# A change to a kernel

A Trainium2 kernel in raw Bass. Each change is traced through the code before it is run; then its result is given, and at the end why.

## The inputs

From the reference program:

~~~python
kernel_name = 'mk_decoder_preln_d1_seqx_r2_4d5424'
~~~

The reference program's inputs, by name, type and shape:

~~~text
x: float32 [4, 1024, 512]
ctx_1024: float32 [4, 64, 512]
L0_attn_W_qkv: float32 [512, 3072]
L0_attn_W_out: float32 [1024, 512]
L0_xattn_Wq: float32 [512, 512]
L0_xattn_Wk: float32 [512, 512]
L0_xattn_Wv: float32 [512, 512]
L0_xattn_Wo: float32 [512, 512]
L0_xattn_bo: float32 [512]
L0_xattn_Wbeta: float32 [16, 512]
L0_xattn_bbeta: float32 [16]
L0_xattn_Walpha: float32 [16, 512]
L0_xattn_balpha: float32 [16]
L0_xattn_gq: float32 [32]
L0_xattn_bq: float32 [32]
L0_xattn_gk: float32 [32]
L0_xattn_bk: float32 [32]
L0_ffn_router_w: float32 [512, 8]
L0_ffn_router_b: float32 [8]
L0_ffn_we_gate: float32 [8, 512, 512]
L0_ffn_we_up: float32 [8, 512, 512]
L0_ffn_we_down: float32 [8, 512, 512]
~~~

## The kernel

This version passes the check below. Parts that the changes do not touch are left out, as marked.

~~~python
from contextlib import ExitStack
import concourse.bass as bass
from concourse import mybir
import numpy as np
F32 = mybir.dt.float32
F32R = mybir.dt.float32r
BF16 = mybir.dt.bfloat16
I32 = mybir.dt.int32
U32 = mybir.dt.uint32
ALU = mybir.AluOpType
ACT = mybir.ActivationFunctionType
AXX = mybir.AxisListType.X
P = 128
B, T, D = 4, 1024, 512
TOK = B * T
NT = TOK // P
ET = D // P
H, HD = 16, 64
SCALE = HD ** -0.5
assert SCALE == 0.125
GH = 4
G = H // GH
QT = T // P
GW = 3 * GH * HD
WCOLS = ET * GW
XH, XD = 16, 32
TC = 64
CT = B * TC // P
NE = 8
BLK = 256
REG = TOK + BLK
NBLK = (2 * TOK) // BLK + NE - 1
NTAB = NBLK + 3
EPS = 1e-5
EPS_NORM = 1e-12
HW = D + 4
C_TOK, C_TOP, C_GAP = D, D + 1, D + 2
CREDIT = 2
MASKED = -1e30
def program(nc, io):
    dram = {}
    def scratch(name, shape, dt):
        dram[name] = nc.dram_tensor("scr_" + name, shape, dt).ap()
        return dram[name]
# ... lines 45 to 51 stand in the diff
    scratch("hs", (NE * REG + BLK, HW), F32)
    with ExitStack() as keep:
        scan = {
            "k2": keep.enter_context(nc.sbuf_tensor("scan_k", [P, TC, XD], F32)),
# ... lines 56 to 63 stand in the diff
            "tab": keep.enter_context(nc.sbuf_tensor("tab", [P, 4, NTAB], I32)),
        }
        memory_phase(nc, io, dram, route)
        expert_phase(nc, io, dram, route)
class Room:
# ... lines 69 to 77 left out
    def sb(self, name, shape, dt=F32):
        return self.ctx.enter_context(self.nc.sbuf_tensor(self.name + name, shape, dt))
    def ps(self, name, shape, dt=F32):
        return self.ctx.enter_context(self.nc.psum_tensor(self.name + name, shape, dt))
    def sem(self, name):
        self.sems.append(self.nc.alloc_semaphore(self.name + name))
        return self.sems[-1]
def wait_alone(eng, sem, value, counter):
    eng.wait_ge(sem, value)
    eng.sem_inc(counter, 1)
class Chain:
    def __init__(self, eng, sem, base=0, counter=None):
        self.eng, self.sem, self.base, self.n, self.counter = eng, sem, base, 0, counter
    def do(self, ins):
        ins.then_inc(self.sem, 1)
        self.n += 1
        return self.n
    def sync(self):
        if self.counter is None:
            self.eng.wait_ge(self.sem, self.base + self.n)
        else:
            wait_alone(self.eng, self.sem, self.base + self.n, self.counter)
# ... lines 100 to 110 stand in the diff
        rstd = rm.sb("rstd", [P, 2])
        eps = rm.sb("eps", [P, 1])
# ... lines 113 to 119 stand in the diff
        bk = rm.sb("bk", [P, XD])
        ident = rm.sb("ident", [P, P])
        kx = rm.sb("kx", [P, D])
        sq = rm.sb("sq", [P, D])
        kn = rm.sb("kn", [P, CT, D])
        vn = rm.sb("vn", [P, CT, D])
# ... lines 126 to 131 stand in the diff
        pG = rm.ps("pG", [P, 512])
        pX = [rm.ps(f"pX{i}", [P, 512]) for i in range(2)]
# ... lines 134 to 148 stand in the diff
        s_tr = rm.sem("tr")
        s_trc = rm.sem("trc")
        s_mm = rm.sem("mm")
        s_v = rm.sem("v")
        s_sq = rm.sem("sq")
        s_dve = rm.sem("dve")
        s_kn = rm.sem("kn")
# ... lines 156 to 251 stand in the diff
                for r in range(2):
                    act.wait_ge(s_rt, 2 * c + r + 1)
                    act.activation(st[:, 2 + 2 * r, :], st[:, 1 + 2 * r, :], ACT.Sqrt).then_inc(s_rs, 1)
# ... lines 255 to 274 stand in the diff
                    mm = pe.transpose(pT[c][:, e * P:(e + 1) * P], ctx[:, c, e * P:(e + 1) * P], ident[:, :])
                mm.then_inc(s_tr, 1)
            for c in range(CT):
                pe.wait_ge(s_trc, c + 1)
                if c:
# ... lines 280 to 320 stand in the diff
            def per_head(x):
                return x.unsqueeze(2).broadcast_to([P, XH, XD])
            def per_dim(x):
                return x[:, :].unsqueeze(1).broadcast_to([P, XH, XD])
            for c in range(CT):
# ... lines 326 to 342 left out
                dve.tensor_reduce(st[:, 3, :], heads(sq[:, :]), AXX, ALU.add).then_inc(s_rt, 1)
# ... lines 344 to 346 left out
                dve.tensor_tensor(heads(kn[:, c, :]), heads(kx[:, :]), per_head(st[:, 5, :]),
                                  ALU.mult).then_inc(s_kn, 1)
                dve.wait_ge(s_kn, c + 1)
            for c in range(CT):
# ... lines 351 to 368 stand in the diff
        kl = rm.sb("kl", [P, 2, T], F32R)
        v2 = rm.sb("v2", [P, 2, QT, GH, 2, HD], F32R)
        pb = [rm.sb(f"pb{i}", [P, T // (1 + i)]) for i in range(2)]
# ... lines 372 to 377 left out
        ident = rm.sb("ident", [P, P])
        identb = rm.sb("identb", [P, P], BF16)
        maskb = rm.sb("maskb", [P, P], BF16)
        M = rm.sb("M", [P, XD // 2, XD])
        sp1 = rm.sb("sp1", [P, XD // 2, XD])
        coef = rm.sb("coef", [P, XD // 2])
        S = [rm.ps(f"S{i}", [P, T // (1 + i)]) for i in range(2)]
        PT = [rm.ps(f"PT{i}", [P, 512]) for i in range(2)]
        O = rm.ps("O", [P, 512])
# ... lines 387 to 393 left out
        s_high = rm.sem("high")
        s_wlow = rm.sem("wlow")
        s_xlow = rm.sem("xlow")
        s_zfull = rm.sem("zfull")
        s_zfree = rm.sem("zfree")
        s_rm = rm.sem("rm")
        s_radd = rm.sem("radd")
        s_rhi = rm.sem("rhi")
        s_rot = rm.sem("rot")
# ... lines 403 to 410 left out
        s_pv = rm.sem("pv")
        s_otmp = rm.sem("otmp")
# ... lines 413 to 418 stand in the diff
        NPAIR = U // 2
        ORDER = (7, 0, 6, 1, 5, 2, 4, 3)
        PAIRS = (3, 0, 2, 1)
        TURN = (5, 6, 9, 10)
# ... lines 423 to 456 left out
                    [(i, 1) for i, j in ends(q_steps(u - 3), 4) if j == 3])
        def sums_turn(u):
# ... lines 459 to 464 stand in the diff
            if b is not None:
                zorder.append(("s", b, 0))
# ... lines 467 to 469 left out
        def zbank(z):
            return Z[zi[z] % 2]
        def splits(u):
            n, w = u // GU, u % GU
            out = []
            if n + 1 < NG:
                if w == 2:
                    out.append(("wv", n + 1))
                if w == 7:
                    out.append(("wq", 2 * n + 2))
                if n % G == G - 1 and 8 <= w < 8 + ET:
                    out.append(("x", n // G + 1, w - 8))
# ... lines 482 to 488 stand in the diff
        wcount, xcount = {}, {}
        for p in pieces:
            if p[0] == "x":
                xcount[p] = len(xcount) + 1
# ... lines 493 to 501 left out
        def x_rows(z):
            return (z[1] // (G * GH // 2)) if z[0] == "q" else z[1] // G
        block = rm.ctx.enter_context(nc.Block())
        @block.sync
        def _(sp):
# ... lines 507 to 509 left out
            def stack(hg):
# ... lines 511 to 514 left out
                for r in range(4):
                    sp.dma_start(qs[r * 32:r * 32 + 32, sl, :].bitcast(F32),
                                 rot[sl * 32:sl * 32 + 32, r, :].bitcast(F32)).then_inc(s_stack[sl], 16)
                    for dup in range(2):
                        p0 = dup * 64 + (r % 2) * 32
# ... lines 520 to 522 left out
            def store(k):
# ... lines 524 to 526 left out
                sp.wait_ge(s_ofree, k + 1)
# ... lines 528 to 530 left out
            def store_sums(b):
                sp.wait_ge(s_zfree, zi[("s", b, 0)] + 1)
# ... lines 533 to 540 stand in the diff
                if u % (2 * QT) in (0, QT + 2) and 0 < u < U - QT:
# ... lines 542 to 550 stand in the diff
            gp.wait_ge(s_pool, 1)
            gp.memset(scl[64:P, :], 1.0).then_inc(s_pool, 1)
# ... lines 553 to 555 left out
            def load(k):
                p = pieces[k]
                if k >= 2:
                    q = pieces[k - 2]
                    if q[0] == "x":
                        gp.wait_ge(s_xlow, xcount[q])
# ... lines 562 to 567 stand in the diff
                else:
                    src = io["wv"][p[1] % G]
                gp.dma_start(raw[:, k % 2, :], src).then_inc(s_load[k % 2], 16)
            def low(p):
                k = pidx[p]
                if p[0] != "x":
                    hi, lo = target(p)
                    gp.wait_ge(s_high, k + 1)
                    gp.tensor_tensor(lo, raw[:, k % 2, :], hi.bitcast(F32), ALU.subtract).then_inc(s_wlow, 1)
                if k + 2 < len(pieces):
                    load(k + 2)
            load(0)
            load(1)
            gp.wait_ge(s_pool, 4)
            gp.affine_select(out=identb[:, :], in_=identb[:, :], compare_op=ALU.not_equal, fill=1.0,
# ... lines 583 to 611 stand in the diff
                w = XD // 2
                while w:
                    ch.step(gp.tensor_tensor(sp1[:, :, 0:w], sp1[:, :, 0:w], sp1[:, :, w:2 * w], ALU.add))
# ... lines 615 to 623 left out
            for u in range(U):
                for i, j in ends(q_steps(u - 1), 4):
                    if j % 2:
                        rope_add(i, j // 2)
                for i, c in rope_turn(u):
# ... lines 629 to 634 stand in the diff
                gp.dma_start(dram["mem"][:, :, a * half:(a + 1) * half, :].rearrange("b h i j -> (b h) (i j)"),
                             M[a * 64:(a + 1) * 64, :, :].rearrange("p i j -> p (i j)")).then_inc(s_mem, 16)
            gp.wait_ge(s_mem, 32)
        @block.tensor
        def _(pe):
# ... lines 640 to 643 left out
                pe.matmul(out, lhs(0), rhs(1), start=False, stop=False)
                return pe.matmul(out, lhs(1), rhs(0), start=False, stop=stop)
# ... lines 646 to 654 stand in the diff
                if e == 0:
                    z_ready(("q", i, j))
                mm = split_mm(zbank(("q", i, j))[:, :], lambda k: wq[:, k, e, a * P:(a + 1) * P],
                              lambda k: xT[:, k, e, c * 512:(c + 1) * 512], e == 0, e == ET - 1)
                if e == ET - 1:
                    mm.then_inc(s_zfull, 1)
            def project_v(n, k):
# ... lines 662 to 665 left out
                mm = split_mm(zbank(("v", n, j))[:, tt * 256:(tt + 1) * 256],
# ... lines 667 to 697 left out
            def values(k):
# ... lines 699 to 703 left out
                if k % (GU // 2) == 0:
                    pe.wait_ge(s_zfree, zi[("v", n, 3)] + 1)
                nk = 2 * PAIRS[j] + 2
                for part, ready in ((0, s_pthi), (1, s_ptlo)):
                    pe.wait_ge(ready, done)
                    for kt in range(nk):
                        c0 = P if kt == nk - 1 else 0
                        mm = pe.matmul(O[:, c0:2 * P], v2[:, n % 2, kt, h, :, :].rearrange("p a d -> p (a d)"),
# ... lines 712 to 717 stand in the diff
                q, v = q_steps(u), v_steps(u)
                if q:
                    half = (q[1] + q[2] + 1) // 2
                    for k in range(half, q[2]) if late else range(q[1], half):
                        project(q[0], k)
                if v:
                    half = (v[1] + v[2] + 1) // 2
# ... lines 725 to 733 left out
            for u in range(U + 6):
# ... lines 735 to 737 left out
                if b is not None:
# ... lines 739 to 749 stand in the diff
            act.wait_ge(s_pool, 2)
            act.wait_ge(s_const, 48)
            act.activation(cos[:, :], cos[:, :], ACT.Copy, scale=scl[:, 0:1]).then_inc(s_tab, 1)
            act.activation(sin[:, :], sin[:, :], ACT.Copy, scale=scl[:, 0:1]).then_inc(s_tab, 1)
            def high(p):
                k = pidx[p]
                hi, lo = target(p)
                act.wait_ge(s_load[k % 2], 16 * (k // 2 + 1))
                if p[0] == "x" and p[1]:
                    act.wait_ge(s_zfull, zi[("q", p[1] * G * GH // 2 - 1, 3)] + 1)
                if p[0] == "wq" and p[1]:
                    act.wait_ge(s_zfull, zi[("q", p[1] - 1, 3)] + 1)
                if p[0] == "wv" and p[1]:
                    act.wait_ge(s_zfull, zi[("v", p[1] - 1, 3)] + 1)
                act.activation(hi, raw[:, k % 2, :], ACT.Copy).then_inc(s_high, 1)
            def rope_high(i, c):
                act.wait_ge(s_radd, 4 * i + 2 * c + 2)
                if i:
# ... lines 768 to 774 stand in the diff
                if n >= 2 and j == 0:
                    act.wait_ge(s_pv, (n - 1) * GU // 2)
                act.activation(v2[:, n % 2, 2 * j:2 * j + 2, :, 0, :],
                               zbank(("v", n, j))[:, :].rearrange("p (t h d) -> p t h d", t=2, h=GH),
                               ACT.Copy).then_inc(s_vhi, 1)
            def exps(u):
# ... lines 781 to 783 left out
                cols = (tile_of(u) + 1) * P
                b, col = u // (GU * G), u % (GU * G) // QT * QT + tile_of(u)
                act.activation(pb[u % 2][:, 0:cols], S[u % 2][:, 0:cols], ACT.Exp,
                               bias=nmax[:, u % GU:u % GU + 1], scale=1.0,
                               accum_out=rsum[:, b % 2, col:col + 1]).then_inc(s_exp, 1)
            def part_high(u):
# ... lines 790 to 792 left out
                for s in range(uses[u % QT]):
                    m = min(4, qt + 1 - 4 * s)
                    act.wait_ge(s_ptfull, k + s + 1)
                    act.activation(pt[u % 2][:, 0, 4 * s:4 * s + m, (qt % 2) * P:(qt % 2 + 1) * P],
                                   PT[(k + s) % 2][:, 0:m * P].rearrange("p (k q) -> p k q", k=m),
                                   ACT.Copy).then_inc(s_pthi, 1)
# ... lines 799 to 809 stand in the diff
                if values_turn(u - 1) is not None:
# ... lines 811 to 822 left out
        def _(dve):
            dve.wait_ge(s_tab, 2)
            def x_low(p):
                k = pidx[p]
                hi, lo = target(p)
                dve.wait_ge(s_high, k + 1)
                dve.tensor_tensor(lo, raw[:, k % 2, :], hi.bitcast(F32), ALU.subtract).then_inc(s_xlow, 1)
            def rope_mult(i, j):
                c, a = j // 2, j % 2
                z = ("q", i, j)
                first, second = (cos, sin) if a == 0 else (sin, cos)
                cols = slice(c * 512, (c + 1) * 512)
# ... lines 835 to 842 stand in the diff
                                  zbank(("v", n, j))[:, :].rearrange("p (t h d) -> p t h d", t=2, h=GH),
                                  v2[:, n % 2, 2 * j:2 * j + 2, :, 0, :].bitcast(F32),
                                  ALU.subtract).then_inc(s_zfree, 1)
            def rowmax(u):
                cols = (tile_of(u) + 1) * P
# ... lines 848 to 850 left out
            def part_low(u):
                qt, k = tile_of(u), pt_index(u)
                q = slice((qt % 2) * P, (qt % 2 + 1) * P)
                for s in range(uses[u % QT]):
                    m = min(4, qt + 1 - 4 * s)
                    dve.wait_ge(s_pthi, k + s + 1)
                    dve.tensor_tensor(pt[u % 2][:, 1, 4 * s:4 * s + m, q],
                                      PT[(k + s) % 2][:, 0:m * P].rearrange("p (k q) -> p k q", k=m),
                                      pt[u % 2][:, 0, 4 * s:4 * s + m, q].bitcast(F32),
                                      ALU.subtract).then_inc(s_ptlo, 1)
            def sums(b):
                dve.wait_ge(s_zfull, zi[("s", b, 0)] + 1)
                if b:
                    dve.wait_ge(s_rst, 16 * G * b)
                dve.reciprocal(rT[:, :], zbank(("s", b, 0))[:, 0:P]).then_inc(s_zfree, 1)
            def out_add(k):
                dve.wait_ge(s_otmp, k + 1)
# ... lines 868 to 875 stand in the diff
                v_low(0, j)
            for u in range(U + 6):
                if u < U:
# ... lines 879 to 884 stand in the diff
                    sums(sums_turn(u))
# ... lines 886 to 921 left out
        ident = rm.sb("ident", [P, P])
        zero = rm.sb("zero", [P, BLK // P, HW])
        eps = rm.sb("eps", [P, 1])
# ... lines 925 to 934 left out
        mv = rm.sb("mv", [P, 2, 2])
        sd = rm.sb("sd", [P, 2])
        rs = rm.sb("rs", [P, 2])
# ... lines 938 to 957 left out
        pT = [rm.ps(f"T{i}", [P, 512]) for i in range(2)]
# ... lines 959 to 1036 left out
            def load(r, j):
                t = r * QT + j
                wait_alone(sp, s["ahi"], t - 1 + CR, s["any"])
                wait_alone(sp, s["alo"], t - 1 + CR, s["any"])
                wait_alone(sp, s["x2"], t - 1 + CR, s["any"])
                a = dram["attT"][bass.ds(t, 1), :, :].rearrange("o p (f t) -> p (o f) t", t=P)
                sp.dma_start(att[:, j % 2, :, :], a).then_inc(s[f"attl{j % 2}"], 16)
                d = dram["rinv"].rearrange("h b q p -> h (b q) p")[:, bass.ds(t, 1), :]
                d = d.rearrange("(f a) o p -> a (o f) p", a=2)
                for a in range(2):
                    sp.dma_start(rb[a * 64:(a + 1) * 64, j % 2, :, :],
                                 d[a].partition_broadcast(64)).then_inc(s[f"attl{j % 2}"], 16)
                sp.dma_start(x[:, j % 2, :], io["x"][bass.ds(t * P, P), :]).then_inc(s[f"xl{j % 2}"], 16)
            def step(r, i):
                if i == LAG and here(r, QT):
                    wait_alone(sp, s["mwp"], 4 * (r + 1) + CR, s["any"])
                    load_memory(r + 1)
                if here(r, i + 2):
                    load(r, i + 2)
                if here(r, i - 2):
                    t = r * QT + i - 2
                    wait_alone(sp, s["x3"], t + 1 + CR, s["any"])
                    sp.dma_start(io["out"][bass.ds(t * P, P), :], x3[:, i % 2, :]).then_inc(s[f"st3{i % 2}"], 16)
# ... lines 1060 to 1100 left out
            def step(r, i):
                t = r * QT + i
                if here(r, i):
                    gp.wait_ge(s["x2"], t + 1 + CR)
                    if after(r, i, 4):
                        gp.wait_ge(s["x3"], t - 3 + CR)
                    gp.tensor_tensor(x2b[:, i % 4, :], x2[:, i % 2, :], bo[:, :], ALU.add).then_inc(s["x2b"], 1)
                if here(r, i - 1):
                    j = i - 1
                    gp.wait_ge(s["hrs"], t)
                    if after(r, j, 2):
                        gp.wait_ge(s["T"], turned("q", r, j - 2))
                    gp.tensor_tensor(qn[:, j % 2, :].rearrange("p (h j) -> p h j", h=XH),
                                     qc[:, j % 2, :].rearrange("p (h j) -> p h j", h=XH),
                                     hs3[:, j % 2, :].unsqueeze(2).broadcast_to([P, XH, XD]),
                                     ALU.mult).then_inc(s["qn"], 1)
                if here(r, i + 2):
                    att_scale(r, i + 2)
                if here(r, i - 4):
                    j = i - 4
                    wait_alone(gp, s["pos"], t - 4 + 1 + CR, s["any"])
                    for k in range(2):
                        gp.indirect_dma_start(dram["hs"][:, :],
                                              bass.IndirectOffsetOnAxis(ap=pi[:, j % QT, k:k + 1], axis=0),
                                              hn[:, j % QT, :], None).then_inc(s[f"sc{j % 4}"], 16)
                    if after(r, j, 2):
                        gp.wait_ge(s[f"sc{(j - 2) % 4}"], 32 * (r * QT // 4 + (j - 2) // 4 + 1))
                        gp.sem_inc(s["scd"], 1)
# ... lines 1129 to 1136 left out
            pe.sem_inc(s["T"], CR)
# ... lines 1138 to 1437 left out
def expert_phase(nc, io, dram, route):
    with Room(nc, "e_") as rm:
        WM = ET * D
        RT = BLK // P
        raw = rm.sb("raw", [P, 3, WM])
        w = rm.sb("w", [P, 3, 2, WM], F32R)
        rows = rm.sb("rows", [P, RT, HW])
# ... lines 1445 to 1455 left out
        ident = rm.sb("ident", [P, P])
        part = rm.sb("part", [P, 1], I32)
        partf = rm.sb("partf", [P, 1])
        same = rm.sb("same", [P, NTAB])
        first = rm.sb("first", [P, NTAB])
        source = rm.sb("source", [P, 3, NTAB], I32)
        ix = rm.sb("ix", [P, 3], I32)
        pT, pG, pU, pY = ([rm.ps(f"{n}{i}", [P, 512]) for i in range(2)] for n in "TGUY")
# ... lines 1464 to 1487 left out
            gp.tensor_copy(partf[:, :], part[:, :]).then_inc(s["part"], 1)
# ... lines 1489 to 1702 left out
    wqk = [rows(np.concatenate([two(q, i), two(k, i)], axis=2).reshape(D, 2 * P)) for i in range(H // 2)]
# ... lines 1704 to 1707 left out
    rot = np.tile(angles.T, (GH, 1))
# ... lines 1709 to 1724 left out
    io = {n[3:]: nc.dram_tensor(n, x.shape, mybir.dt.from_np(x.dtype), kind="ExternalInput").ap()
          for n, x in arrays.items()}
# ... lines 1727 to 1730 left out
~~~

## The check

Each version is built for the chip and then run in the instruction-level simulator with its race detector on. The run must end, and the outputs must be finite and agree with the reference within bounds. A version can fail by a data race, a semaphore race, a deadlock, NaN or inf, wrong values, a read of memory that it has not written, or a refusal by the build. The simulator fills memory that was never written with NaN and refuses most reads of bytes that still belong to an earlier tile.

## Change 1, to the kernel above

~~~diff
--- before.py
+++ after.py
@@ -45,7 +45,7 @@
     scratch("xnT", (B, D, T), F32)
     scratch("kc", (B * TC, D), F32)
     scratch("vc", (B * TC, D), F32)
-    scratch("ba", (B * TC, 2 * XH), F32)
+    scratch("ba", (2 * XH, B * TC), F32)
     scratch("mem", (B, XH, XD, XD), F32)
     scratch("attT", (NT, P, 8 * P), F32)
     scratch("rinv", (H, B, QT, P), F32)
@@ -56,8 +56,13 @@
             "v2": keep.enter_context(nc.sbuf_tensor("scan_v", [P, TC, XD // 2], F32)),
             "ab": keep.enter_context(nc.sbuf_tensor("scan_ab", [P, 2, TC], F32)),
         }
-        context_phase(nc, io, dram, scan)
-        attention_phase(nc, io, dram, scan)
+        early = {
+            "xT": keep.enter_context(nc.sbuf_tensor("early_xT", [P, 2, ET, T], F32R)),
+            "wq": keep.enter_context(nc.sbuf_tensor("early_wq", [P, 2, ET, 2 * P], F32R)),
+            "wv": keep.enter_context(nc.sbuf_tensor("early_wv", [P, 2, ET, GH * HD], F32R)),
+        }
+        context_phase(nc, io, dram, scan, early)
+        attention_phase(nc, io, dram, scan, early)
     with ExitStack() as keep:
         route = {
             "expert": keep.enter_context(nc.sbuf_tensor("expert", [P, NTAB], F32)),
@@ -100,11 +105,12 @@
     def step(self, ins):
         self.do(ins)
         self.sync()
-def context_phase(nc, io, dram, scan):
+def context_phase(nc, io, dram, scan, early):
     with Room(nc, "c_") as rm:
-        xt = rm.sb("xt", [P, 2, 4, D])
+        xT, wq, wv = early["xT"], early["wq"], early["wv"]
+        xt = rm.sb("xt", [P, QT, D])
         xn = rm.sb("xn", [P, 2, D])
-        xs = rm.sb("xs", [P, 2, ET, T // 2])
+        raw = rm.sb("raw", [P, 2, T])
         bst = rm.sb("bst", [P, 6])
         mv = rm.sb("mv", [P, 2, 2])
         sd = rm.sb("sd", [P, 2])
@@ -113,7 +119,7 @@
         ctx = rm.sb("ctx", [P, CT, D])
         ctxT = rm.sb("ctxT", [P, ET, CT * P])
         wk = rm.sb("wk", [P, ET, D])
-        wv = rm.sb("wv", [P, ET, D])
+        wvc = rm.sb("wvc", [P, ET, D])
         wg = rm.sb("wg", [P, ET, 2 * XH])
         gb = rm.sb("gb", [P, 2 * XH])
         gk = rm.sb("gk", [P, XD])
@@ -126,6 +132,7 @@
         st = rm.sb("st", [P, 6, XH])
         gt = rm.sb("gt", [P, CT, 2 * XH])
         gt2 = rm.sb("gt2", [P, CT, 2 * XH])
+        gT = rm.sb("gT", [2 * XH, CT * P])
         pT = [rm.ps(f"pT{i}", [P, 512]) for i in range(2)]
         pK = rm.ps("pK", [P, 512])
         pV = rm.ps("pV", [P, 512])
@@ -134,15 +141,17 @@
         s_any = rm.sem("any")
         s_eps = rm.sem("eps")
         s_x = [rm.sem(f"x{i}") for i in range(2)]
+        s_raw = [rm.sem(f"raw{i}") for i in range(2)]
+        s_whi = rm.sem("whi")
+        s_wlo = rm.sem("wlo")
         s_bn = rm.sem("bn")
         s_mv = rm.sem("mv")
         s_sd = rm.sem("sd")
         s_rstd = rm.sem("rstd")
         s_xn = rm.sem("xn")
         s_xt = rm.sem("xt")
-        s_xs = rm.sem("xs")
-        s_xst = [rm.sem(f"xst{i}") for i in range(2)]
-        s_xfree = rm.sem("xfree")
+        s_xhi = rm.sem("xhi")
+        s_xlo = rm.sem("xlo")
         s_id = rm.sem("id")
         s_in = rm.sem("in")
         s_pk = rm.sem("pk")
@@ -156,96 +165,68 @@
         s_g1 = rm.sem("g1")
         s_g2 = rm.sem("g2")
         s_g3 = rm.sem("g3")
+        s_gT = rm.sem("gT")
+        s_gc = rm.sem("gc")
         s_rt = rm.sem("rt")
         s_rs = rm.sem("rs")
         s_out = rm.sem("out")
-        s_scan = rm.sem("scan")
         n_in = 16 * 7
         block = rm.ctx.enter_context(nc.Block())
         @block.sync
         def _(sp):
             sp.dma_start(ident[:, :], io["ident"]).then_inc(s_id, 16)
+            for half in range(2):
+                rows = io["x"][half * T // 2:(half + 1) * T // 2, :]
+                sp.dma_start(xt[:, half * 4:half * 4 + 4, :], rows.rearrange("(j p) d -> p j d", p=P)
+                             ).then_inc(s_x[half], 16)
             sp.dma_start(ctx[:, :, :], io["ctx"].rearrange("(t p) d -> p t d", p=P)).then_inc(s_in, 16)
-            for dst, src in ((wk, "wkT"), (wv, "wvT"), (wg, "wgT")):
+            for dst, src in ((wk, "wkT"), (wvc, "wvT"), (wg, "wgT")):
                 sp.dma_start(dst[:, :, :], io[src].rearrange("(e p) n -> p e n", p=P)).then_inc(s_in, 16)
             sp.dma_start(gb[:, :], io["gbias"].partition_broadcast(P)).then_inc(s_in, 16)
             sp.dma_start(gk[:, :], io["gk"].partition_broadcast(P)).then_inc(s_in, 16)
             sp.dma_start(bk[:, :], io["bk"].partition_broadcast(P)).then_inc(s_in, 16)
-            sp.wait_ge(s_kn, CT)
-            sp.wait_ge(s_v, CT)
-            sp.wait_ge(s_g3, CT)
             for c in range(CT):
                 rows = slice(c * P, (c + 1) * P)
+                sp.wait_ge(s_v, c + 1)
+                sp.dma_start(dram["vc"][rows, :], vn[:, c, :]).then_inc(s_out, 16)
+                sp.wait_ge(s_kn, c + 1)
                 sp.dma_start(dram["kc"][rows, :], kn[:, c, :]).then_inc(s_out, 16)
-                sp.dma_start(dram["vc"][rows, :], vn[:, c, :]).then_inc(s_out, 16)
-                sp.dma_start(dram["ba"][rows, :], gt[:, c, :]).then_inc(s_out, 16)
-            sp.wait_ge(s_out, 16 * 3 * CT)
-            n = 0
-            for half in range(2):
-                for b in range(B):
-                    p0 = half * B * XH + b * XH
-                    dst = slice(p0, p0 + XH)
-                    rows = slice(b * TC, (b + 1) * TC)
-                    sp.dma_start(scan["k2"][dst, :, :],
-                                 dram["kc"][rows, :].rearrange("t (h j) -> h t j", h=XH)).then_inc(s_scan, 16)
-                    v = dram["vc"][rows, :].rearrange("t (h a i) -> h a t i", h=XH, a=2)
-                    sp.dma_start(scan["v2"][dst, :, :], v[:, half]).then_inc(s_scan, 16)
-                    for a in range(2):
-                        sp.dma_start(scan["ab"][dst, a, :],
-                                     dram["ba"][rows, a * XH:(a + 1) * XH].rearrange("t h -> h t"),
-                                     allow_slow_non_contiguous=True).then_inc(s_scan, 16)
-                    n += 4
-            sp.wait_ge(s_scan, 16 * n)
+            sp.wait_ge(s_gc, CT)
+            sp.dma_start(dram["ba"][:, :], gT[:, :]).then_inc(s_out, 16)
+            sp.wait_ge(s_out, 16 * (2 * CT + 1))
         @block.gpsimd
         def _(gp):
             gp.memset(eps[:, :], EPS).then_inc(s_eps, 1)
-            def load(b, half):
-                rows = io["x"][bass.ds(b * T + half * T // 2, T // 2), :]
-                gp.dma_start(xt[:, half, :, :], rows.rearrange("(j p) d -> p j d", p=P)).then_inc(s_x[half], 16)
-            def batch(b, more):
-                for half in range(2):
-                    wait_alone(gp, s_xs, b * QT + 4 * half + 4 + CREDIT, s_any)
-                    dst = dram["xnT"][bass.ds(b, 1), :, half * T // 2:(half + 1) * T // 2]
-                    gp.dma_start(dst.rearrange("o (e p) t -> p (o e) t", p=P), xs[:, half, :, :]
-                                 ).then_inc(s_xst[half], 16)
-                    if more:
-                        load(b + 1, half)
-                if more:
-                    for half in range(2):
-                        gp.wait_ge(s_xst[half], 16 * (b + 1))
-                        gp.sem_inc(s_xfree, 1)
-            for half in range(2):
-                load(0, half)
-            with gp.Fori(0, B - 1) as b:
-                batch(b, True)
-            batch(B - 1, False)
-            for half in range(2):
-                gp.wait_ge(s_xst[half], 16 * B)
+            gp.dma_start(raw[:, 0, :], io["wqk"][0]).then_inc(s_raw[0], 16)
+            gp.dma_start(raw[:, 1, :], io["wv"][0]).then_inc(s_raw[1], 16)
+            for i, w in enumerate((wq, wv)):
+                gp.wait_ge(s_whi, i + 1)
+                gp.tensor_tensor(w[:, 1, :, :].rearrange("p e n -> p (e n)"), raw[:, i, :],
+                                 w[:, 0, :, :].rearrange("p e n -> p (e n)").bitcast(F32),
+                                 ALU.subtract).then_inc(s_wlo, 1)
         @block.scalar
         def _(act):
-            def norm_batch(b):
-                def ln_scale(t):
-                    act.wait_ge(s_mv, b * QT + t + 1)
-                    act.activation(sd[:, t % 2:t % 2 + 1], mv[:, t % 2, 1:2], ACT.Sqrt, bias=eps[:, 0:1],
-                                   scale=1.0).then_inc(s_sd, 1)
-                ln_scale(0)
-                for t in range(QT):
-                    if t + 1 < QT:
-                        ln_scale(t + 1)
-                    if t % 4 == 0:
-                        act.wait_ge(s_xfree, 2 * b + t // 4 - 1 + CREDIT)
-                    act.wait_ge(s_xt, b * QT + t + 1)
-                    act.activation(xs[:, t // 4, :, (t % 4) * P:(t % 4 + 1) * P],
-                                   pX[t % 2][:, :].rearrange("p (e t) -> p e t", e=ET), ACT.Copy).then_inc(s_xs, 1)
-            act.sem_inc(s_xs, CREDIT)
-            act.sem_inc(s_xfree, CREDIT)
+            def ln_scale(t):
+                act.wait_ge(s_mv, t + 1)
+                act.activation(sd[:, t % 2:t % 2 + 1], mv[:, t % 2, 1:2], ACT.Sqrt, bias=eps[:, 0:1],
+                               scale=1.0).then_inc(s_sd, 1)
             act.wait_ge(s_eps, 1)
-            norm_batch(0)
+            ln_scale(0)
+            for t in range(QT):
+                if t + 1 < QT:
+                    ln_scale(t + 1)
+                act.wait_ge(s_xt, t + 1)
+                act.activation(xT[:, 0, :, t * P:(t + 1) * P],
+                               pX[t % 2][:, :].rearrange("p (e t) -> p e t", e=ET), ACT.Copy).then_inc(s_xhi, 1)
             act.wait_ge(s_in, n_in)
             for c in range(CT):
                 act.wait_ge(s_tr, c + 1)
                 act.activation(ctxT[:, :, c * P:(c + 1) * P], pT[c][:, :].rearrange("p (e t) -> p e t", e=ET),
                                ACT.Copy).then_inc(s_trc, 1)
+            for i, w in enumerate((wq, wv)):
+                act.wait_ge(s_raw[i], 16)
+                act.activation(w[:, 0, :, :].rearrange("p e n -> p (e n)"), raw[:, i, :],
+                               ACT.Copy).then_inc(s_whi, 1)
             for c in range(CT):
                 act.wait_ge(s_mm, 3 * c + 2)
                 act.activation(vn[:, c, :], pV[:, :], ACT.Copy).then_inc(s_v, 1)
@@ -255,20 +236,20 @@
             for c in range(CT):
                 act.wait_ge(s_g1, c + 1)
                 act.activation(gt2[:, c, :], gt[:, c, :], ACT.Exp, scale=-1.0).then_inc(s_g2, 1)
-            with act.Fori(1, B) as b:
-                norm_batch(b)
+            for c in range(CT):
+                act.wait_ge(s_gT, c + 1)
+                act.activation(gT[:, c * P:(c + 1) * P], pT[c][0:2 * XH, 0:P], ACT.Copy).then_inc(s_gc, 1)
         @block.tensor
         def _(pe):
-            def norm_batch(b):
-                for t in range(QT):
-                    pe.wait_ge(s_xn, b * QT + t + 1)
-                    pe.wait_ge(s_xs, b * QT + t - 2 + 1 + CREDIT)
-                    for e in range(ET):
-                        mm = pe.transpose(pX[t % 2][:, e * P:(e + 1) * P], xn[:, t % 2, e * P:(e + 1) * P],
-                                          ident[:, :])
-                    mm.then_inc(s_xt, 1)
             pe.wait_ge(s_id, 16)
-            norm_batch(0)
+            for t in range(QT):
+                pe.wait_ge(s_xn, t + 1)
+                if t >= 2:
+                    pe.wait_ge(s_xlo, t - 1)
+                for e in range(ET):
+                    mm = pe.transpose(pX[t % 2][:, e * P:(e + 1) * P], xn[:, t % 2, e * P:(e + 1) * P],
+                                      ident[:, :])
+                mm.then_inc(s_xt, 1)
             pe.wait_ge(s_in, n_in)
             for c in range(CT):
                 for e in range(ET):
@@ -280,41 +261,46 @@
                     pe.wait_ge(s_pk, c)
                     pe.wait_ge(s_g1, c)
                     pe.wait_ge(s_v, c)
-                for out, w, n in ((pK, wk, D), (pV, wv, D), (pG, wg, 2 * XH)):
+                for out, w, n in ((pK, wk, D), (pV, wvc, D), (pG, wg, 2 * XH)):
                     for e in range(ET):
                         mm = pe.matmul(out[:, 0:n], ctxT[:, e, c * P:(c + 1) * P], w[:, e, :],
                                        start=e == 0, stop=e == ET - 1)
                     mm.then_inc(s_mm, 1)
-            with pe.Fori(1, B) as b:
-                norm_batch(b)
+            for c in range(CT):
+                pe.wait_ge(s_g3, c + 1)
+                pe.wait_ge(s_trc, c + 1)
+                pe.transpose(pT[c][0:2 * XH, 0:P], gt[:, c, :], ident[:, :]).then_inc(s_gT, 1)
         @block.vector
         def _(dve):
             ch = Chain(dve, s_dve)
-            def norm_batch(b):
-                def stats(t):
-                    i = b * QT + t
-                    if t % 4 == 0:
-                        dve.wait_ge(s_x[t // 4], 16 * (b + 1))
-                    dve.bn_stats(bst[:, :], xt[:, t // 4, t % 4, :]).then_inc(s_bn, 1)
-                    wait_alone(dve, s_bn, i + 1, s_any)
-                    dve.bn_aggr(mv[:, t % 2, :], bst[:, :]).then_inc(s_mv, 1)
-                    dve.wait_ge(s_mv, i + 1)
-                def normalise(t):
-                    i = b * QT + t
-                    dve.wait_ge(s_sd, i + 1)
-                    dve.reciprocal(rstd[:, t % 2:t % 2 + 1], sd[:, t % 2:t % 2 + 1]).then_inc(s_rstd, 1)
-                    dve.wait_ge(s_rstd, i + 1)
-                    if t >= 2:
-                        dve.wait_ge(s_xt, i - 1)
-                    dve.tensor_scalar(xn[:, t % 2, :], xt[:, t // 4, t % 4, :], mv[:, t % 2, 0:1],
-                                      rstd[:, t % 2:t % 2 + 1], ALU.subtract, ALU.mult).then_inc(s_xn, 1)
-                stats(0)
-                for t in range(QT):
-                    if t + 1 < QT:
-                        stats(t + 1)
-                    normalise(t)
-                dve.wait_ge(s_xt, (b + 1) * QT)
-            norm_batch(0)
+            def stats(t):
+                dve.wait_ge(s_x[t // 4], 16)
+                dve.bn_stats(bst[:, :], xt[:, t, :]).then_inc(s_bn, 1)
+                dve.wait_ge(s_bn, t + 1)
+                dve.bn_aggr(mv[:, t % 2, :], bst[:, :]).then_inc(s_mv, 1)
+                dve.wait_ge(s_mv, t + 1)
+            def normalise(t):
+                dve.wait_ge(s_sd, t + 1)
+                dve.reciprocal(rstd[:, t % 2:t % 2 + 1], sd[:, t % 2:t % 2 + 1]).then_inc(s_rstd, 1)
+                dve.wait_ge(s_rstd, t + 1)
+                if t >= 2:
+                    dve.wait_ge(s_xt, t - 1)
+                dve.tensor_scalar(xn[:, t % 2, :], xt[:, t, :], mv[:, t % 2, 0:1],
+                                  rstd[:, t % 2:t % 2 + 1], ALU.subtract, ALU.mult).then_inc(s_xn, 1)
+            def low(t):
+                dve.wait_ge(s_xhi, t + 1)
+                cols = slice(t * P, (t + 1) * P)
+                dve.tensor_tensor(xT[:, 1, :, cols], pX[t % 2][:, :].rearrange("p (e t) -> p e t", e=ET),
+                                  xT[:, 0, :, cols].bitcast(F32), ALU.subtract).then_inc(s_xlo, 1)
+            stats(0)
+            for t in range(QT):
+                if t + 1 < QT:
+                    stats(t + 1)
+                normalise(t)
+                if t:
+                    low(t - 1)
+            low(QT - 1)
+            dve.wait_ge(s_xn, QT)
             dve.wait_ge(s_in, n_in)
             def heads(x):
                 return x.rearrange("p (h j) -> p h j", h=XH)
@@ -351,18 +337,20 @@
                 dve.wait_ge(s_g2, c + 1)
                 ch.step(dve.tensor_scalar(gt2[:, c, :], gt2[:, c, :], 1.0, None, ALU.add))
                 dve.reciprocal(gt[:, c, :], gt2[:, c, :]).then_inc(s_g3, 1)
-            with dve.Fori(1, B) as b:
-                norm_batch(b)
-def attention_phase(nc, io, dram, scan):
+def attention_phase(nc, io, dram, scan, early):
     with Room(nc, "a_") as rm:
-        wq = rm.sb("wq", [P, 2, ET, 2 * P], F32R)
-        wv = rm.sb("wv", [P, 2, ET, GH * HD], F32R)
-        xT = rm.sb("xT", [P, 2, ET, T], F32R)
+        wq, wv, xT = early["wq"], early["wv"], early["xT"]
         raw = rm.sb("raw", [P, 2, T])
         cos = rm.sb("cos", [P, T])
         sin = rm.sb("sin", [P, T])
         scl = rm.sb("scl", [P, 1])
-        tmp = rm.sb("tmp", [P, 2, 4, 512])
+        tmp = rm.sb("tmp", [P, 2, 2, 512])
+        part = rm.sb("part", [P, 2, 512])
+        xt = rm.sb("xt", [P, D])
+        xs = rm.sb("xs", [P, D])
+        bst = rm.sb("bst", [P, 6])
+        mv = rm.sb("mv", [P, 2])
+        nw = rm.sb("nw", [P, 5])
         rot = rm.sb("rot", [P, 4, T], F32R)
         qs = rm.sb("qs", [P, 2, T], F32R)
         kh = rm.sb("kh", [P, 2, T], F32R)
@@ -413,6 +401,15 @@
         s_ofree = rm.sem("ofree")
         s_ost = [rm.sem(f"ost{i}") for i in range(4)]
         s_rst = rm.sem("rst")
+        s_scan = rm.sem("scan")
+        s_x = rm.sem("x")
+        s_bn = rm.sem("bn")
+        s_mv = rm.sem("mv")
+        s_rstd = rm.sem("rstd")
+        s_xn = rm.sem("xn")
+        s_xt = rm.sem("xt")
+        s_xs = rm.sem("xs")
+        s_xst = rm.sem("xst")
         NG = B * G
         U = NG * GH * QT
         GU = GH * QT
@@ -459,6 +456,14 @@
             if u >= GU * G and u % (GU * G) == 4:
                 return u // (GU * G) - 1
             return None
+        def values_done(u):
+            return sum(max(0, (u - 1 - d) // QT + 1) for d in TURN)
+        TILES = (3, 15, 27, 39, 51, 63, 75, 87)
+        def tile_in(u, lag):
+            b, w = (u - lag) // (GU * G), (u - lag) % (GU * G)
+            if u >= lag and w in TILES and b + 1 < B:
+                return b * QT + TILES.index(w)
+            return None
         zorder = [("q", 0, j) for j in range(4)] + [("v", 0, j) for j in range(4)]
         for u in range(-4, U + 6):
             b = sums_turn(u)
@@ -482,7 +487,7 @@
                 if w == 23:
                     out.append(("wq", 2 * n + 3))
             return out
-        pieces = [("x", 0, e) for e in range(ET)] + [("wq", 0), ("wv", 0), ("wq", 1)]
+        pieces = [("wq", 1)]
         for u in range(U):
             pieces += splits(u)
         pidx = {p: k for k, p in enumerate(pieces)}
@@ -533,8 +538,25 @@
                 for g in range(G):
                     sp.dma_start(dram["rinv"][g * GH:(g + 1) * GH, b:b + 1, :, :].rearrange("h o q p -> h (o q) p"),
                                  rT[g * GH * QT:(g + 1) * GH * QT, :]).then_inc(s_rst, 16)
+            def store_tile(m):
+                b, t = m // QT + 1, m % QT
+                sp.wait_ge(s_xs, 2 * m + 2)
+                sp.dma_start(dram["xnT"][b:b + 1, :, t * P:(t + 1) * P].rearrange("o (e p) t -> p (o e) t", p=P),
+                             xs[:, :].rearrange("p (e t) -> p e t", e=ET)).then_inc(s_xst, 16)
             stack(0)
             stack(1)
+            for half in range(2):
+                for b in range(B):
+                    p0 = half * B * XH + b * XH
+                    dst = slice(p0, p0 + XH)
+                    rows = slice(b * TC, (b + 1) * TC)
+                    sp.dma_start(scan["k2"][dst, :, :],
+                                 dram["kc"][rows, :].rearrange("t (h j) -> h t j", h=XH)).then_inc(s_scan, 16)
+                    v = dram["vc"][rows, :].rearrange("t (h a i) -> h a t i", h=XH, a=2)
+                    sp.dma_start(scan["v2"][dst, :, :], v[:, half]).then_inc(s_scan, 16)
+                    for a in range(2):
+                        sp.dma_start(scan["ab"][dst, a, :], dram["ba"][a * XH:(a + 1) * XH, rows]
+                                     ).then_inc(s_scan, 16)
             for u in range(U + 6):
                 if values_turn(u - 1) is not None:
                     store(values_turn(u - 1))
@@ -542,9 +564,12 @@
                     stack(u // QT + 1)
                 if sums_turn(u - 1) is not None:
                     store_sums(sums_turn(u - 1))
+                if tile_in(u, 10) is not None:
+                    store_tile(tile_in(u, 10))
             sp.wait_ge(s_rst, 16 * G * B)
             for i in range(4):
                 sp.wait_ge(s_ost[i], 16 * NPAIR // 4)
+            sp.wait_ge(s_xst, 16 * QT * (B - 1))
         @block.gpsimd
         def _(gp):
             gp.memset(scl[0:64, :], SCALE).then_inc(s_pool, 1)
@@ -562,6 +587,7 @@
                     else:
                         gp.wait_ge(s_wlow, wcount[q])
                 if p[0] == "x":
+                    gp.wait_ge(s_xst, 16 * QT * p[1])
                     src = dram["xnT"][p[1], p[2] * P:(p[2] + 1) * P, :]
                 elif p[0] == "wq":
                     src = io["wqk"][pair_of(p[1])]
@@ -583,29 +609,44 @@
                              base=0, pattern=[[-1, P]], channel_multiplier=1).then_inc(s_pool, 1)
             gp.affine_select(out=maskb[:, :], in_=maskb[:, :], compare_op=ALU.is_ge, fill=MASKED,
                              base=0, pattern=[[-1, P]], channel_multiplier=1).then_inc(s_pool, 1)
-            for p in pieces[0:6]:
-                low(p)
             def rope_add(i, c):
                 gp.wait_ge(s_zfree, zi[("q", i, 2 * c + 1)] + 1)
-                gp.tensor_tensor(tmp[:, c, 0, :], tmp[:, c, 0, :], tmp[:, c, 1, :],
-                                 ALU.subtract).then_inc(s_radd, 1)
-                gp.tensor_tensor(tmp[:, c, 2, :], tmp[:, c, 2, :], tmp[:, c, 3, :], ALU.add).then_inc(s_radd, 1)
+                gp.tensor_tensor(tmp[:, c, 0, :], tmp[:, c, 0, :], part[:, 0, :], ALU.subtract).then_inc(s_radd, 1)
+                gp.tensor_tensor(tmp[:, c, 1, :], tmp[:, c, 1, :], part[:, 1, :], ALU.add).then_inc(s_radd, 1)
             def rope_low(i, c):
                 cols = slice(c * 512, (c + 1) * 512)
                 for r in range(2):
                     gp.wait_ge(s_rhi, 4 * i + 2 * c + r + 1)
-                    gp.tensor_tensor(rot[:, 2 + r, cols], tmp[:, c, 2 * r, :], rot[:, r, cols].bitcast(F32),
+                    gp.tensor_tensor(rot[:, 2 + r, cols], tmp[:, c, r, :], rot[:, r, cols].bitcast(F32),
                                      ALU.subtract).then_inc(s_rot, 1)
+            def fetch_tile(m):
+                if m:
+                    gp.wait_ge(s_xt, 2 * m)
+                gp.dma_start(xt[:, :], io["x"][T + m * P:T + (m + 1) * P, :]).then_inc(s_x, 16)
+            rs = Chain(gp, s_rstd)
+            rs.step(gp.memset(nw[:, 4:5], -0.5))
+            def norm_tile(m):
+                gp.wait_ge(s_mv, m + 1)
+                rs.step(gp.tensor_scalar(nw[:, 0:1], mv[:, 1:2], EPS, None, ALU.add))
+                rs.step(gp.tensor_tensor(nw[:, 1:2], nw[:, 0:1], nw[:, 4:5], ALU.pow))
+                rs.step(gp.tensor_tensor(nw[:, 2:3], nw[:, 1:2], nw[:, 1:2], ALU.mult))
+                rs.step(gp.tensor_tensor(nw[:, 2:3], nw[:, 2:3], nw[:, 0:1], ALU.mult))
+                rs.step(gp.tensor_scalar(nw[:, 2:3], nw[:, 2:3], -0.5, 1.5, ALU.mult, ALU.add))
+                rs.step(gp.tensor_tensor(nw[:, 3:4], nw[:, 1:2], nw[:, 2:3], ALU.mult))
+                gp.tensor_scalar(xt[:, :], xt[:, :], mv[:, 0:1], nw[:, 3:4], ALU.subtract,
+                                 ALU.mult).then_inc(s_xn, 1)
             for c in range(2):
                 rope_add(0, c)
                 rope_low(0, c)
-            low(pieces[6])
+            low(pieces[0])
             ch = Chain(gp, s_sc)
             half = XD // 2
             bv = scan["v2"]
-            ch.do(gp.memset(M[:, :, :], 0.0))
-            ch.step(gp.tensor_tensor(bv[:, :, :], bv[:, :, :],
-                                     scan["ab"][:, 0, :].unsqueeze(2).broadcast_to([P, TC, half]), ALU.mult))
+            def context_start():
+                gp.wait_ge(s_scan, 16 * 32)
+                ch.do(gp.memset(M[:, :, :], 0.0))
+                ch.step(gp.tensor_tensor(bv[:, :, :], bv[:, :, :],
+                                         scan["ab"][:, 0, :].unsqueeze(2).broadcast_to([P, TC, half]), ALU.mult))
             def context_row(t):
                 kt = scan["k2"][:, t:t + 1, :].broadcast_to([P, half, XD])
                 ch.step(gp.tensor_tensor(sp1[:, :, :], M[:, :, :], kt, ALU.mult))
@@ -629,6 +670,12 @@
                     rope_low(i, c)
                 for p in splits(u):
                     low(p)
+                if tile_in(u, 0) is not None:
+                    fetch_tile(tile_in(u, 0))
+                if tile_in(u, 3) is not None:
+                    norm_tile(tile_in(u, 3))
+                if u == 9:
+                    context_start()
                 if u % (2 * QT) in (11, 14):
                     context_row(2 * (u // (2 * QT)) + u % (2 * QT) // 14)
             for a in range(2):
@@ -646,9 +693,12 @@
             def z_ready(z):
                 if zi[z] >= 2:
                     pe.wait_ge(s_zfree, zi[z] - 1)
-                if z[0] != "s":
-                    pe.wait_ge(s_xlow, xcount[("x", x_rows(z), ET - 1)])
-                    pe.wait_ge(s_wlow, wcount[("wq" if z[0] == "q" else "wv", z[1])])
+                if z[0] in ("q", "v"):
+                    x, w = ("x", x_rows(z), ET - 1), ("wq" if z[0] == "q" else "wv", z[1])
+                    if x in xcount:
+                        pe.wait_ge(s_xlow, xcount[x])
+                    if w in wcount:
+                        pe.wait_ge(s_wlow, wcount[w])
             def project(i, k):
                 j, e = k // 4, k % 4
                 c, a = j // 2, j % 2
@@ -712,6 +762,16 @@
                                        pt[j % 2][:, part, kt, c0:2 * P],
                                        start=kt == 0 and part == 0, stop=kt == nk - 1 and part == 1)
                 mm.then_inc(s_pv, 1)
+            def turn_tile(u, m, a):
+                if m + a:
+                    pe.wait_ge(s_xs, 2 * m + a)
+                pe.wait_ge(s_xn, m + 1)
+                if values_done(u):
+                    pe.wait_ge(s_ofree, values_done(u))
+                for k in range(2):
+                    mm = pe.transpose(O[:, (2 + k) * P:(3 + k) * P],
+                                      xt[:, (2 * a + k) * P:(2 * a + k + 1) * P], ident[:, :])
+                mm.then_inc(s_xt, 1)
             def fill(u, late):
                 if u >= U:
                     return
@@ -739,11 +799,18 @@
                     z_ready(("s", b, 0))
                     pe.wait_ge(s_exp, GU * G * (b + 1))
                     pe.transpose(zbank(("s", b, 0))[:, 0:P], rsum[:, b % 2, :], ident[:, :]).then_inc(s_zfull, 1)
+                for a in range(2):
+                    if tile_in(u, 5 + 4 * a) is not None:
+                        turn_tile(u, tile_in(u, 5 + 4 * a), a)
                 fill(u, 0)
                 if 2 <= u < U + 2:
                     turn(u - 2)
                 fill(u, 1)
                 if values_turn(u) is not None:
+                    for a in range(2):
+                        for lag in range(1, 4):
+                            if tile_in(u, 5 + 4 * a + lag) is not None:
+                                pe.wait_ge(s_xs, 2 * tile_in(u, 5 + 4 * a + lag) + a + 1)
                     values(values_turn(u))
         @block.scalar
         def _(act):
@@ -768,7 +835,7 @@
                     for sl in range(2):
                         act.wait_ge(s_stack[sl], 192 * i)
                 for r in range(2):
-                    act.activation(rot[:, r, c * 512:(c + 1) * 512], tmp[:, c, 2 * r, :],
+                    act.activation(rot[:, r, c * 512:(c + 1) * 512], tmp[:, c, r, :],
                                    ACT.Copy).then_inc(s_rhi, 1)
             def v_high(n, j):
                 act.wait_ge(s_zfull, zi[("v", n, j)] + 1)
@@ -799,11 +866,9 @@
             def out_low(k):
                 act.wait_ge(s_pv, k + 1)
                 act.activation(otmp[:, :], O[HD:P, 0:2 * P], ACT.Copy).then_inc(s_otmp, 1)
-            for p in pieces[0:6]:
-                high(p)
             for c in range(2):
                 rope_high(0, c)
-            high(pieces[6])
+            high(pieces[0])
             for j in range(4):
                 v_high(0, j)
             for u in range(U + 6):
@@ -835,8 +900,23 @@
                 dve.wait_ge(s_zfull, zi[z] + 1)
                 if i:
                     dve.wait_ge(s_rot, 4 * i - 2 + 2 * c)
-                dve.tensor_tensor(tmp[:, c, a, :], zbank(z)[:, :], first[:, cols], ALU.mult).then_inc(s_rm, 1)
-                dve.tensor_tensor(tmp[:, c, 2 + a, :], zbank(z)[:, :], second[:, cols], ALU.mult).then_inc(s_zfree, 1)
+                if a and i + c:
+                    dve.wait_ge(s_radd, 4 * i + 2 * c)
+                out = (tmp[:, c, 0, :], tmp[:, c, 1, :]) if a == 0 else (part[:, 0, :], part[:, 1, :])
+                dve.tensor_tensor(out[0], zbank(z)[:, :], first[:, cols], ALU.mult).then_inc(s_rm, 1)
+                dve.tensor_tensor(out[1], zbank(z)[:, :], second[:, cols], ALU.mult).then_inc(s_zfree, 1)
+            def tile_stats(m):
+                dve.wait_ge(s_x, 16 * (m + 1))
+                dve.bn_stats(bst[:, :], xt[:, :]).then_inc(s_bn, 1)
+                dve.wait_ge(s_bn, m + 1)
+                if m:
+                    dve.wait_ge(s_xn, m)
+                dve.bn_aggr(mv[:, :], bst[:, :]).then_inc(s_mv, 1)
+            def tile_out(m, a):
+                dve.wait_ge(s_xt, 2 * m + a + 1)
+                if m:
+                    dve.wait_ge(s_xst, 16 * m)
+                dve.tensor_copy(xs[:, a * 2 * P:(a + 1) * 2 * P], O[:, 2 * P:4 * P]).then_inc(s_xs, 1)
             def v_low(n, j):
                 dve.wait_ge(s_vhi, 4 * n + j + 1)
                 dve.tensor_tensor(v2[:, n % 2, 2 * j:2 * j + 2, :, 1, :],
@@ -868,8 +948,6 @@
                 if k >= 4:
                     dve.wait_ge(s_ost[k % 4], 16 * (k // 4))
                 dve.tensor_tensor(ot[:, k % 4, :], O[0:HD, 0:2 * P], otmp[:, :], ALU.add).then_inc(s_ofree, 1)
-            for e in range(ET):
-                x_low(("x", 0, e))
             for j in range(4):
                 rope_mult(0, j)
             for j in range(4):
@@ -879,6 +957,11 @@
                     rowmax(u)
                 if values_turn(u - 1) is not None:
                     out_add(values_turn(u - 1))
+                if tile_in(u, 2) is not None:
+                    tile_stats(tile_in(u, 2))
+                for a in range(2):
+                    if tile_in(u, 5 + 4 * a) is not None:
+                        tile_out(tile_in(u, 5 + 4 * a), a)
                 for i, j in ends(q_steps(u - 1), 4):
                     rope_mult(i, j)
                 if sums_turn(u) is not None:
~~~

### Trace

1. Hunks in order.
- Scratch `ba` becomes (32, 256).
- `xT`, `wq`, `wv` move into `early`, shared by both phases.
- Context phase: `xt` [P, 8, D], `raw` replaces `xs`, `wvc`, `gT` [32, 256]; new `s_raw`, `s_whi`, `s_wlo`, `s_xhi`, `s_xlo`, `s_gT`, `s_gc`.
- Context SP, GpSimd, ACT, PE, DVE: batch 0 only, hi/lo written straight into `xT`, `wq`, `wv`; gates transposed through `pT[c]`; scan loads removed.
- Attention: `tmp` halves; `part`, `xt`, `xs`, `bst`, `mv`, `nw` and nine semaphores are new; `values_done`, `tile_in`; `pieces` starts at `("wq", 1)`.
- Attention SP: scan loads, `store_tile`. GpSimd: `s_xst` wait in `load`, `rope_add` on `part`, `fetch_tile`, `norm_tile`, `context_start`.
- PE: guarded `z_ready`, `turn_tile` into `O[:, 256:512]`, `s_xs` waits before `values`. ACT and DVE: `tmp` indices, `tile_stats`, `tile_out`, prologue splits removed.

2. Context `pX`, `xn`, `mv`, `sd`. ACT reads `pX[t % 2]` after `s_xt >= t+1`, DVE `low(t)` after `s_xhi >= t+1`, and PE tile t+2 waits `s_xlo >= t+1`: one engine at a time in the bank. `xn` reuse waits `s_xt >= t-1`. Does `bn_aggr(t+2)` overwrite `mv[:, t % 2]` under `normalise(t)`? DVE order for t = 0: normalise(0), stats(2); t = 1: normalise(1), low(0). `stats(2)` waits `s_bn >= 3`, raised by a `bn_stats` queued after normalise(0) on the FIFO DVE queue. ACT's read of `mv` finished at `s_sd >= 1`. `ln_scale(2)` rewrites `sd[:, 0]` after `s_mv >= 3`, which follows DVE's `s_rstd >= 1`. No cycle: of PE's tiles low(6) needs none past tile 6, and PE tile 7 needs low(5), issued at t = 6.

3. Context gates and weights. `pT[c][0:32, 0:128]` is rewritten after `s_trc >= c+1` and `s_g3 >= c+1`; input `gt[:, c, :]` is [128, 32], so the output is [32, 128]. ACT copies after `s_gT`, SP stores after `s_gc >= 2`. `s_out`: 2·2+1 = 5 DMAs, 80, equal to `16 * (2 * CT + 1)`. `raw` rows are 1024 = ET·256, as are `wq[:, 0]` and `wv[:, 0]`; chain `s_raw[i]`, `s_whi`, subtract. `s_wlo` is never waited in this phase; the end of `Room` (lines 69 to 77) is left out.

4. Scan loads. 2·4·(1+1+2) = 32 DMAs; `context_start` waits the full 512 at u = 9, before the first `context_row` at u = 11. `ba[a*16:(a+1)*16, rows]` is [16, 64], contiguous, matching `ab[dst, a, :]`. Gate rows were written under the new layout in step 3.

5. Pieces. GU = 32, U = 512, GU·G = 128. The list begins wq1, wv1 (u = 2), wq2 (u = 7). `load(0)`, `load(1)` fetch wq1 and wv1; `high(wq1)` waits `s_zfull` for ("q", 0, 3); `low(wq1)` then loads wq2. The x names of batch 0, ("wq", 0) and ("wv", 0) are absent from `xcount`/`wcount` and are skipped by the guards. Are x pieces fetched before their tiles are stored? Batch 1 pieces split at n = 3, w = 8..11, u = 104..107. Piece e = 0 is loaded by `low(wv4)` at u = 98, e = 1 by `low(wq8)` at u = 103. The wait is `s_xst >= 128`. Tile 7 starts at u = 87: fetch 87, stats 89, norm 90, turns 92 and 96, store 97. All precede 98. SP work before that at u ≤ 97 needs `stack(13)` at u = 96 or earlier, fed by GpSimd steps already issued. No deadlock.

6. `s_xst` counting. Store m follows `s_xs >= 2m+2`, and `tile_out(m)` follows `s_xst >= 16m`, so one store is in flight at a time; totals 128, 256, 384 are exact. `s_x` likewise: fetch m waits `s_xt >= 2m`, both turns of tile m−1, which also frees `xt`.

7. Tile chain, m = 0, 1, 23. `bn_stats` after `s_x`; `bn_aggr` after `s_bn` and `s_xn >= m`, so `mv` and `nw` are free. `bst` rewrite follows `s_x`, behind fetch, `s_xt`, `s_xn`, `s_mv`. In-place normalisation of `xt` follows `s_mv`, hence `bn_stats`. Each `nw` step syncs on `s_rstd`; `nw[:, 4:5]` is set first. The value is y = (v+ε)^−0.5 refined by y(1.5 − 0.5·(v+ε)·y²), the right Newton step. The Trainium skill does not say whether GpSimd accepts `ALU.pow` or two pointer scalars; operands are SBUF and fp32. m = 23 is b = 2, u = 343, rows 1024+23·128 = 3968..4096, in bounds; store goes to batch 3, tile 7. `xs` column e·128+t holds `xt[t, e·128+p]`, as `store_tile` rearranges.

8. Bank `O`. Three users now: `values` (0:256), ACT/DVE evacuation, and `turn_tile`/`tile_out` (256:512). The Trainium skill, PSUM page, states that two engines in one bank and quadrant collide even on disjoint columns. `values_turn` is left out; TURN gives turns at u ≡ 5, 6, 1 (from 9), 2 (from 10) mod 8. Turns of tiles fall at u = 8, 12, 20, 24, 32, 36, …, 92, 96: always ≡ 0 or 4, never a values turn. At u = 8 `values_done` = 2 (turns 5, 6), at 12 it is 4, at 20 it is 2+2+2+2 = 8 (5, 13; 6, 14; 9, 17; 10, 18). PE waits `s_ofree` for that count, and `out_add` follows `s_otmp`, so ACT and DVE are out of the bank. `tile_out` waits `s_xt`; the next `values` (u = 9 after 8, 13 after 12: lag 1) waits `s_xs >= 2m+a+1`. Later values follow on PE's queue. `turn_tile` waits `s_xs >= 2m+a` before overwriting. Written bits: each `values` group opens with `start` at kt = 0, c0 = 0, covering 0:256, and no transpose falls inside a group. On DVE, `out_add` for turn 6 is issued at u = 7, ahead of `tile_out` at 8, so no cycle.

9. `part`. DVE writes it for a = 1 after `s_radd >= 4i+2c`: (0,1) waits 2, (1,0) waits 4, exactly the previous `rope_add` pair. `rope_add` waits `s_zfree` for z (i, 2c+1), raised by the second multiply, behind the first on the DVE queue. Arithmetic: A·cos − B·sin and A·sin + B·cos, unchanged. In the prologue DVE `rope_mult(0, 3)` needs GpSimd `rope_add(0, 0)`, which needs only `rope_mult(0, 1)`; GpSimd reaches it with no piece waits before it. `tmp[:, c]` rewrite keeps `s_rot >= 4i-2+2c`, covering ACT via `s_rhi`.

10. Space. Attention gains `part` 4 KiB, `xt` 2, `xs` 2, loses 8 KiB of `tmp`, plus about 52 bytes; `early` (32+8+8 KiB) only moves. Context: scan 12.5 + early 48 + about 76 KiB, well below 208. PSUM allocation is unchanged.

11. Weighing. No certain fault appears in the printed lines. The riskiest new access is the transpose into `O[:, 256:512]`, closed by `pe.wait_ge(s_ofree, values_done(u))` and the `s_xs` wait before `values`. Open points: `ALU.pow` on GpSimd at build, and the unprinted phase boundary. The forecast is a pass.

Verdict before the run: it passes the check (chance of passing: 62 in 100).

### Result

The version passed the check. It also gave the right result on a Trainium2 chip.

## Why change 1 passed

A near version failed with a data race:

~~~text
PsumBankConflict: PSUM bank conflict (core 0): PE WRITE(a_O) and the earlier DVE READ(a_O) both use PSUM bank 5, partitions 0-31, and nothing orders them: the earlier instruction is DVE instruction #114 and engine PE is only synchronized with DVE instructions through #111.
Prior Instruction I-22459 : DVE TensorTensor wait:S[a_otmp]>=2 out=[dt.float32@a_ot_set+256:[[1024, 64], [1, 256]]] in=[dt.float32@a_O_set:[[512, 64], [1, 256]], dt.float32@a_otmp_set:[[256, 64], [1, 256]]] op=AluOpType.add  update:S[a_ofree]++1
[cut]
~~~

From that version to this one (the hunks that bear on the fault; one other is left out):

~~~diff
--- before.py
+++ after.py
@@ -457,5 +457,7 @@
                 return u // (GU * G) - 1
             return None
-        TILES = (3, 14, 25, 36, 47, 58, 69, 80)
+        def values_done(u):
+            return sum(max(0, (u - 1 - d) // QT + 1) for d in TURN)
+        TILES = (3, 15, 27, 39, 51, 63, 75, 87)
         def tile_in(u, lag):
             b, w = (u - lag) // (GU * G), (u - lag) % (GU * G)
@@ -761,8 +763,10 @@
                                        start=kt == 0 and part == 0, stop=kt == nk - 1 and part == 1)
                 mm.then_inc(s_pv, 1)
-            def turn_tile(m, a):
+            def turn_tile(u, m, a):
                 if m + a:
                     pe.wait_ge(s_xs, 2 * m + a)
                 pe.wait_ge(s_xn, m + 1)
+                if values_done(u):
+                    pe.wait_ge(s_ofree, values_done(u))
                 for k in range(2):
                     mm = pe.transpose(O[:, (2 + k) * P:(3 + k) * P],
@@ -797,6 +801,6 @@
                     pe.transpose(zbank(("s", b, 0))[:, 0:P], rsum[:, b % 2, :], ident[:, :]).then_inc(s_zfull, 1)
                 for a in range(2):
-                    if tile_in(u, 5 + 2 * a) is not None:
-                        turn_tile(tile_in(u, 5 + 2 * a), a)
+                    if tile_in(u, 5 + 4 * a) is not None:
+                        turn_tile(u, tile_in(u, 5 + 4 * a), a)
                 fill(u, 0)
                 if 2 <= u < U + 2:
@@ -804,4 +808,8 @@
                 fill(u, 1)
                 if values_turn(u) is not None:
+                    for a in range(2):
+                        for lag in range(1, 4):
+                            if tile_in(u, 5 + 4 * a + lag) is not None:
+                                pe.wait_ge(s_xs, 2 * tile_in(u, 5 + 4 * a + lag) + a + 1)
                     values(values_turn(u))
         @block.scalar
@@ -953,6 +961,6 @@
                     tile_stats(tile_in(u, 2))
                 for a in range(2):
-                    if tile_in(u, 6 + 2 * a) is not None:
-                        tile_out(tile_in(u, 6 + 2 * a), a)
+                    if tile_in(u, 5 + 4 * a) is not None:
+                        tile_out(tile_in(u, 5 + 4 * a), a)
                 for i, j in ends(q_steps(u - 1), 4):
                     rope_mult(i, j)
~~~

The weakest place is bank `O`. `turn_tile` transposes into `O[:, (2 + k) * P:(3 + k) * P]` while `out_low` and `out_add` read columns 0:256. The Trainium skill, "PSUM — Partial Sum Buffer", gives the rule: two engines in one bank and quadrant collide even on disjoint columns.

The line that holds is `pe.wait_ge(s_ofree, values_done(u))`. At u = 8 it waits for 2. `out_add` raises `s_ofree` after `s_otmp`, so ACT has left too.

The near version had no such wait. Its message names the DVE side: `wait:S[a_otmp]>=2`, update `a_ofree`, which is `out_add(1)`. The PE instruction is cut; it is likely the first `turn_tile`, at u = 3 + 5 = 8 in both versions. Its only wait there was `s_xn >= 1`, and PE was synchronized through #111, short of #114. `values` also writes `O`; what orders it behind `out_add` is left out.

The reverse order rests on `pe.wait_ge(s_xs, ...)` before `values`, and on turns at u ≡ 0 or 4 mod 8, where `TURN` puts no values turn. Removing either alone is not run.

The trace in hindsight. The forecast was right. Step 8 decided it; its counts 2, 4 and 8 recount correctly.

Step 2 is false once: "`stats(2)`" is placed at t = 0. The order is t = 0: stats(1), normalise(0); t = 1: stats(2), normalise(1), low(0). stats(2) still follows normalise(0), so the closure stands.

Step 10 is off in one figure: the printed tensors of the context phase, without scan and `early`, come to about 67 KiB, not 76. The sum stays well below 208.

Step 8 inferred `values_turn` from TURN. Step 5 rested on left-out `stack` lines, and step 3 left the end of `Room` open.

The build and the chip run settle `ALU.pow` and the pointer scalars on GpSimd. The race detector found nothing at the phase boundary.

To carry over. When a change puts a new TensorE write into unused columns of a PSUM bank that ScalarE or VectorE already read, check for a wait in each direction, counted by hand at the first turns. Disjoint columns do not separate the engines.
